# A change to a kernel

A Trainium2 kernel in raw Bass for eight cores. Each change is traced through the code before it is run; then its result is given, and at the end why.

## The inputs

From the reference program:

~~~python
kernel_name = 'mk_seq_preln_d1_jaxref_1024_5deb16'
def setup_inputs(seed: int = 0):
    np.random.seed(seed)
    _w = jnp.asarray
    def _L0_attn_setup():
        import jax, jax.numpy as jnp
        import numpy as np
        HEAD_SIZE = 64
        key = jax.random.key(seed)
        ks = jax.random.split(key, 5)
        B, N, D, H, E, O = (2, 2048, 1024, 16, HEAD_SIZE, 1024)
        return {'query': jax.random.normal(ks[0], (B, N, D), dtype=jnp.float32), 'Wq': jax.random.normal(ks[1], (H, D, E), dtype=jnp.float32) / np.sqrt(D), 'Wk': jax.random.normal(ks[2], (H, D, E), dtype=jnp.float32) / np.sqrt(D), 'Wv': jax.random.normal(ks[3], (H, D, E), dtype=jnp.float32) / np.sqrt(D), 'Wp': jax.random.normal(ks[4], (H * E, O), dtype=jnp.float32) / np.sqrt(H * E), 'bp': jnp.zeros((O,), dtype=jnp.float32)}
    _L0_attn_in = _L0_attn_setup()
    def _L0_ffn_setup():
        import jax, jax.numpy as jnp
        import numpy as np
        THRESHOLD = 0.1
        key = jax.random.key(seed)
        k1, k2, k3 = jax.random.split(key, 3)
        B, S, D, E = (4, 4096, 1024, 8)
        inputs = jax.random.normal(k1, (B, S, D), dtype=jnp.float32)
        gate_w = jax.random.normal(k2, (D, E), dtype=jnp.float32) * 0.02
        gate_b = jnp.zeros((E,), dtype=jnp.float32)
        expert_w = jax.random.normal(k3, (E, D, D), dtype=jnp.float32) * 0.02
        expert_b = jnp.zeros((E, D), dtype=jnp.float32)
        return {'inputs': inputs, 'gate_w': gate_w, 'gate_b': gate_b, 'expert_w': expert_w, 'expert_b': expert_b}
    _L0_ffn_in = _L0_ffn_setup()
    _d = {
        "L0_attn_query": _L0_attn_in["query"],
        "L0_attn_Wq": _L0_attn_in["Wq"],
        "L0_attn_Wk": _L0_attn_in["Wk"],
        "L0_attn_Wv": _L0_attn_in["Wv"],
        "L0_attn_Wp": _L0_attn_in["Wp"],
        "L0_attn_bp": _L0_attn_in["bp"],
        "L0_ffn_gate_w": _L0_ffn_in["gate_w"],
        "L0_ffn_gate_b": _L0_ffn_in["gate_b"],
        "L0_ffn_expert_w": _L0_ffn_in["expert_w"],
        "L0_ffn_expert_b": _L0_ffn_in["expert_b"],
    }
    _x0 = _d["L0_attn_query"]
    _d["L0_attn_query"] = jax.random.normal(jax.random.fold_in(jax.random.key(seed), 1), (4, 4096, 1024), dtype=_x0.dtype)
    del _x0
    return _d
~~~

## The kernel

This version passes the check below. Parts that the changes do not touch are left out, as marked.

~~~python
import numpy as np
from contextlib import ExitStack
import concourse.bass as bass
import concourse.mybir as mybir
from concourse.bass_utils import run_bass_kernel_spmd
F32 = mybir.dt.float32
BF16 = mybir.dt.bfloat16
AF = mybir.ActivationFunctionType
ALU = mybir.AluOpType
AX = mybir.AxisListType.X
CFG_FULL = dict(D=1024, H=16, NSEQ=4096, QH=2048, NE=8)
def build_program(cfg):
    D, H, NSEQ, QH, NE = (cfg[k] for k in ("D", "H", "NSEQ", "QH", "NE"))
    DC = D // 128
    NP = H // 2
    NT = QH // 128
    TB = 512
    NTB = NSEQ // TB
    NQB = QH // TB
    NCH = NSEQ // 128
    NB = NP * NQB
    NS = NB * NCH
    NTASK = NE * 2
    NOST = 4
    NEST = 4
    nc = bass.Bass(trn_type="TRN2", target_bir_lowering=False)
    def dram_in(name, shape):
        return nc.dram_tensor(name, shape, F32, kind="ExternalInput").ap()
# ... lines 29 to 33 left out
    bp = dram_in("bp", [1, D])
# ... lines 35 to 37 left out
    be = dram_in("be", [NE, D])
    idn = dram_in("idn", [128, 128])
    sel = dram_in("sel", [128, 128])
    y = nc.dram_tensor("y", [QH, D], F32, kind="ExternalOutput").ap()
    Kd = nc.dram_tensor("Kd", [NP, 128, 2, NSEQ], BF16, kind="Internal").ap()
    Qd = nc.dram_tensor("Qd", [NP, 128, 2, QH], BF16, kind="Internal").ap()
    Vd = nc.dram_tensor("Vd", [NP, 128, NCH, 256], BF16, kind="Internal").ap()
    es = ExitStack()
    with es:
        def sb(name, shape, dt=F32):
            return es.enter_context(nc.sbuf_tensor(name, shape, dt))
        ident = sb("ident", [128, 128])
# ... lines 50 to 56 left out
        gwh = sb("gwh", [128, DC * NE], BF16)
        gwl = sb("gwl", [128, DC * NE], BF16)
        gbr = sb("gbr", [128, NE])
        s_all = sb("s_all", [128, NT * NE])
        gsc = sb("gsc", [128, 6 * NE + 8])
        sTb = sb("sTb", [8, 128])
        base = (nc.sbuf_base + 63) // 64 * 64
        K1 = 1024
        def at(name, off, shape, dt=F32):
            return nc.alloc_sbuf_tensor_at(name, shape, dt, offset=base + off)
# ... lines 67 to 75 left out
        oh = at("oh", 104 * K1, [128, NP * QH], BF16)
        ol = at("ol", 136 * K1, [128, NP * QH], BF16)
        wph = at("wph", 168 * K1, [128, DC * D], BF16)
        wpl = at("wpl", 184 * K1, [128, DC * D], BF16)
# ... lines 80 to 89 left out
        wst = [at("wst%d" % i, 184 * K1 + 4 * K1 * i, [128, D]) for i in range(2)]
        ost = [at("ost%d" % i, 192 * K1 + 2 * K1 * i, [128, 2 * TB], BF16) for i in range(NOST)]
        acc = at("acc", 0, [128, NT * D])
        bpr = at("bpr", 64 * K1, [128, D])
        weh = [at("weh0", 70 * K1, [128, DC * TB], BF16), at("weh1", 168 * K1, [128, DC * TB], BF16)]
        wel = [at("wel0", 78 * K1, [128, DC * TB], BF16), at("wel1", 176 * K1, [128, DC * TB], BF16)]
        est = [at("est%d" % i, 86 * K1 + 2 * K1 * i, [128, TB]) for i in range(NEST)]
        ln2 = at("ln2", 94 * K1, [128, D])
        besb = at("besb", 98 * K1, [NE, D])
        xh2 = at("xh2", 104 * K1, [128, DC * QH], BF16)
        xl2 = at("xl2", 136 * K1, [128, DC * QH], BF16)
        def psum(on, name, w):
            return on.enter_context(nc.psum_tensor(name, [128, w], F32))
# ... lines 103 to 114 left out
            psP = [psum(e1, "psP%d" % i, 1024) for i in range(2)]
        def sm(name):
            return es.enter_context(nc.semaphore(name))
        tTr, tG, tS, tP, tB, tPj, tX, tGm, tSt, tBe, tY = (
            sm(n) for n in ("tTr", "tG", "tS", "tP", "tB", "tPj", "tX", "tGm", "tSt", "tBe", "tY"))
        aRs, aHi, aW, aG, aE, aD, aO, aWp, aGe, aSc, aEw = (
            sm(n) for n in ("aRs", "aHi", "aW", "aG", "aE", "aD", "aO", "aWp", "aGe", "aSc", "aEw"))
        vIn, vSt, vLn, vLo, vW, vG, vP, vR, vN, vO, vWp = (
            sm(n) for n in ("vIn", "vSt", "vLn", "vLo", "vW", "vG", "vP", "vR", "vN", "vO", "vWp"))
        vX, vZ, vNm, vS, vBe, vEw, vY = (sm(n) for n in ("vX", "vZ", "vNm", "vS", "vBe", "vEw", "vY"))
        dC, dP0, dP7, dBp, dBe, dO = (sm(n) for n in ("dC", "dP0", "dP7", "dBp", "dBe", "dO"))
        dX = [sm("dX%d" % i) for i in range(2)]
        dW = [sm("dW%d" % i) for i in range(2)]
# ... lines 128 to 134 left out
        def gens(tb):
            out = [("k", p) for p in range(NP)]
            if tb < NQB:
                out += [("q", p) for p in range(NP)]
            return out + [("v", (h, t)) for h in range(2) for t in range(4)]
        def first_gen(tb):
            return 24 * min(tb, NQB) + 16 * max(tb - NQB, 0)
        NG = first_gen(NTB)
        NLN = NSEQ // 128
        def side(tb, j):
            return (4 * (tb + 1) + j // 4, j % 4) if tb + 1 < NTB and j < 16 else (None, None)
        def weight_chunk(tb, j):
            return 8 + j if tb == 0 and j < 16 else None
        WSRC = [wk] * 8 + [wq] * 8 + [wv] * 8
        WHI = [wkh] * 8 + [wqh] * 8 + [wvh] * 8
        WLO = [wkl] * 8 + [wql] * 8 + [wvl] * 8
        def wcols(q):
            c = q % 8
            return slice(c * D, (c + 1) * D)
        def xt_half(buf, L, h):
            return bass.AP(buf[(L // 4) % 2], h * 4 * TB + (L % 4) * 128, [[DC * TB, 128], [TB, 4], [1, 128]])
        def x2_half(buf, t, h):
            return bass.AP(buf, h * 4 * QH + t * 128, [[DC * QH, 128], [QH, 4], [1, 128]])
        def out_parts(g, kind):
            o = ost[g % NOST]
            if kind == "v":
                return tuple(bass.AP(o, z * 128, [[2 * TB, 128], [256, 4], [1, 128]]) for z in range(2))
            return o[:, 0:TB], o[:, TB:2 * TB]
        def ph(b, s):
            return pb[b][:, s * 1024 + 1:(s + 1) * 1024:2]
        def steps_after(B):
            return (B + 1) * NCH
        DRIP = 8
        DW_ = TB // DRIP
        def sync_prog(e):
            def x_tile(L):
                if L >= 2:
                    e.wait_ge(vLn, L - 1)
                e.dma_start(xst[L % 2][:, :], xin[L * 128:(L + 1) * 128, :]).then_inc(dX[L % 2], 16)
            def w_chunk(q):
                c = q % 8
                if q >= 2:
                    e.wait_ge(vW, q - 1)
                e.dma_start(wst[q % 2][:, :], WSRC[q][c * 128:(c + 1) * 128, :]).then_inc(dW[q % 2], 16)
            x_tile(0)
            w_chunk(0)
            e.dma_start(ident[:, :], idn[:, :]).then_inc(dC, 16)
            x_tile(1)
            w_chunk(1)
            e.dma_start(selm[:, :], sel[:, :]).then_inc(dC, 16)
            e.dma_start(gstg[:, :].rearrange("p (c g) -> p c g", c=DC),
                        gw[:, :].rearrange("(c dp) g -> dp c g", dp=128)).then_inc(dC, 16)
            e.dma_start(gbr[:, :], gb[:, :].broadcast_to([128, NE])).then_inc(dC, 16)
            x_tile(2)
            w_chunk(2)
            w_chunk(3)
            x_tile(3)
            for q in range(4, 8):
                w_chunk(q)
            def first_pair(tb, sem):
                e.dma_start(kb[0][:, :].rearrange("p (z n) -> p z n", z=2)[:, :, tb * TB:(tb + 1) * TB],
                            Kd[0, :, :, tb * TB:(tb + 1) * TB]).then_inc(sem, 16)
                e.dma_start(vb[0][:, tb * 1024:(tb + 1) * 1024].rearrange("p (c f) -> p c f", c=4),
                            Vd[0, :, tb * 4:(tb + 1) * 4, :]).then_inc(sem, 16)
            def stored(g):
                for s in range(NOST):
                    n = (g - s) // NOST + 1
                    if n > 0:
                        e.wait_ge(dS[s], 16 * n)
# ... lines 204 to 226 left out
            def q_block(B):
                p, qb = divmod(B, NQB)
                b = B % 3
                if B >= 3:
                    e.wait_ge(tS, (B - 2) * NCH)
                e.dma_start(qb_[b][:, :].rearrange("p (z n) -> p z n", z=2),
                            Qd[p, :, :, qb * TB:(qb + 1) * TB]).then_inc(dQ[b], 16)
            stored(first_gen(NQB) - 1)
            q_block(0)
            q_block(1)
            stored(NG - 5)
            first_pair(NTB - 1, dP7)
            stored(NG - 1)
            nwp = 0
            for B in range(NB):
                p, qb = divmod(B, NQB)
                if qb == 0 and p + 1 < NP:
                    if p == 0:
                        e.wait_ge(tG, NG)
                    else:
                        e.wait_ge(tP, NQB * NCH * p)
                    e.dma_start(kb[(p + 1) % 2][:, :].rearrange("p (z n) -> p z n", z=2),
                                Kd[p + 1, :, :, :]).then_inc(dKV[(p + 1) % 2], 16)
# ... lines 250 to 259 left out
            def res_tile(t):
                e.dma_start(acc[:, t * D:(t + 1) * D], xin[t * 128:(t + 1) * 128, :]).then_inc(dR[t // 8], 16)
            e.wait_ge(tP, NQB * NCH * (NP - 1))
            for t in range(8):
                res_tile(t)
            e.wait_ge(tS, NS)
            e.dma_start(bpr[:, :], bp[:, :].broadcast_to([128, D])).then_inc(dBp, 16)
            e.wait_ge(tP, NS)
            for t in range(8, NT):
                res_tile(t)
            def expert_chunk(ti, c):
                ei, h = divmod(ti, 2)
                n = ti * DC + c
                if n >= NEST:
                    e.wait_ge(vEw, n - NEST + 1)
                e.dma_start(est[n % NEST][:, :], we[ei, c * 128:(c + 1) * 128, h * TB:(h + 1) * TB]).then_inc(dE[n % NEST], 16)
            for c in range(NEST):
                expert_chunk(0, c)
            e.wait_ge(vO, NB)
            e.dma_start(besb[:, :], be[:, :]).then_inc(dBe, 16)
            for c in range(NEST, DC):
                expert_chunk(0, c)
            for ti in range(1, NTASK):
                for c in range(DC):
                    expert_chunk(ti, c)
                    if ti == NTASK - 1:
# ... lines 286 to 291 left out
        def y_tile(e, ti, t):
            h = ti % 2
            e.wait_ge(vY, ti * NT + t + 1)
            e.dma_start(y[t * 128:(t + 1) * 128, h * TB:(h + 1) * TB],
                        acc[:, t * D + h * TB:t * D + (h + 1) * TB]).then_inc(dO, 16)
        def tensor_prog(e):
            def mm3(out, lh, ll, rh, rl, start, stop):
                e.matmul(out, lh, rh, start=start, stop=False)
                e.matmul(out, lh, rl, start=False, stop=False)
                return e.matmul(out, ll, rh, start=False, stop=stop)
# ... lines 302 to 390 left out
            def spread(B):
                e.wait_ge(aD, B + 1)
                if B >= 1:
                    e.wait_ge(vR, DRIP * B)
                e.matmul(psB[:, :], selm[:, :], den[:, :], start=True, stop=True).then_inc(tB, 1)
            def attend(k):
                for n in (2 * k, 2 * k + 1):
                    values(n)
                for n in (2 * k, 2 * k + 1):
                    sums(n)
# ... lines 401 to 412 left out
            def project_out(t):
                ps = psP[t % 2]
                if t >= 2:
                    e.wait_ge(vX, t - 1)
                else:
                    e.wait_ge(aE, NS)
                if t == 0:
                    e.wait_ge(vWp, 16)
                if t % 4 == 0:
                    e.wait_ge(vO, NB - NQB + t // 4 + 1)
                for p in range(NP):
                    os = slice(p * QH + t * 128, p * QH + (t + 1) * 128)
                    for h in range(2):
                        ws = slice(p * D + h * TB, p * D + (h + 1) * TB)
                        r = mm3(ps[:, h * TB:(h + 1) * TB], oh[:, os], ol[:, os], wph[:, ws], wpl[:, ws],
                                p == 0, p == NP - 1)
                r.then_inc(tPj, 1)
            def transposes2(t):
                L = NLN + t
                e.wait_ge(vLn, L + 1)
                if t >= 1:
                    e.wait_ge(vLo, 2 * L)
                else:
                    e.wait_ge(vN, NB)
                for h in range(2):
                    for j in range(4):
                        c = h * 4 + j
                        r = e.transpose(psX[:, c * 128:(c + 1) * 128], ln2[:, c * 128:(c + 1) * 128], ident[:, :])
                    r.then_inc(tTr, 1)
            def gate(t):
                e.wait_ge(vLo, 2 * (NLN + t + 1))
                if t >= 1:
                    e.wait_ge(vZ, t)
                if t >= 2:
                    e.wait_ge(aSc, t - 1)
                else:
                    e.wait_ge(aD, NB)
                for c in range(DC):
                    xs = slice(c * QH + t * 128, c * QH + (t + 1) * 128)
                    r = mm3(psM[:, 0:NE], xh2[:, xs], xl2[:, xs], gwh[:, c * NE:(c + 1) * NE],
                            gwl[:, c * NE:(c + 1) * NE], c == 0, c == DC - 1)
                r.then_inc(tGm, 1)
            def gates_turned(t):
                e.wait_ge(vS, t + 1)
                e.wait_ge(vZ, min(t + 2, NT))
                e.transpose(psM[0:NE, 128:256], s_all[:, t * NE:(t + 1) * NE], ident[:, :]).then_inc(tSt, 1)
            def expert_bias(t, h):
                if h == 0:
                    e.wait_ge(aSc, t + 1)
                    e.wait_ge(dBe, 16)
                if 2 * t + h > 0:
                    e.wait_ge(vBe, 2 * t + h)
                else:
                    e.wait_ge(vR, DRIP * NB)
                e.matmul(psE[:, :], sTb[0:NE, :], besb[0:NE, h * TB:(h + 1) * TB],
                         start=True, stop=True).then_inc(tBe, 1)
            def expert_tile(ti, t):
                sl = ti % 2
                n = ti * NT + t
                out = psP[(n // 2) % 2][:, (n % 2) * 512:(n % 2 + 1) * 512]
                if n >= 4:
                    e.wait_ge(vY, n - 3)
                else:
                    e.wait_ge(vX, NT)
                if t == 0:
                    e.wait_ge(vEw, DC * (ti + 1))
                if ti == 0:
                    e.wait_ge(vLo, 2 * (NLN + t + 1))
                for c in range(DC):
                    xs = slice(c * QH + t * 128, c * QH + (t + 1) * 128)
                    ws = slice(c * TB, (c + 1) * TB)
                    r = mm3(out, xh2[:, xs], xl2[:, xs], weh[sl][:, ws], wel[sl][:, ws], c == 0, c == DC - 1)
                r.then_inc(tY, 1)
            for i in range(NT + 4):
                if i < NT:
                    project_out(i)
                else:
                    expert_tile(0, i - NT)
                if 4 <= i:
                    gates_turned(i - 4)
                    expert_bias(i - 4, 0)
                if 1 <= i <= NT:
                    transposes2(i - 1)
                if 4 <= i:
                    expert_bias(i - 4, 1)
                if 2 <= i <= NT + 1:
                    gate(i - 2)
            for n in range(4, NTASK * NT):
                expert_tile(n // NT, n % NT)
        def scalar_prog(a):
            def root(L):
                a.wait_ge(vSt, L + 1)
                a.activation(stats[:, 3:4], stats[:, 2:3], AF.Sqrt).then_inc(aRs, 1)
            def upper(L):
                for h in range(2):
                    a.wait_ge(tTr, 2 * L + h + 1)
                    a.copy(xt_half(xth, L, h), psT[L % 2][:, h * 512:(h + 1) * 512]).then_inc(aHi, 1)
            def weight(q):
                a.wait_ge(dW[q % 2], 16 * (q // 2 + 1))
                a.copy(WHI[q][:, wcols(q)], wst[q % 2][:, :]).then_inc(aW, 1)
            for q in range(2):
                weight(q)
# ... lines 515 to 518 left out
                    weight(q)
            a.wait_ge(dC, 64)
            a.copy(gwh[:, :], gstg[:, :]).then_inc(aW, 1)
            for tb in range(NTB):
                for j, (kind, k) in enumerate(gens(tb)):
                    g = first_gen(tb) + j
                    q = weight_chunk(tb, j)
                    if q is not None:
                        weight(q)
                    hi, _ = out_parts(g, kind)
                    a.wait_ge(tG, g + 1)
                    if g >= NOST:
                        a.wait_ge(dS[g % NOST], 16 * (g // NOST))
                    src = psG[g % 4][:, :]
                    if kind == "v":
                        src = src.rearrange("t (p f) -> t p f", p=4)
                    a.copy(hi, src).then_inc(aG, 1)
                    L, phase = side(tb, j)
                    if phase == 0:
# ... lines 538 to 542 left out
            def expo(n):
                a.wait_ge(tS, n + 1)
                if n >= 4:
                    a.wait_ge(tP, n - 3)
                a.activation(pb[n % 4].bitcast(F32)[:, :], psS[n % 2][:, :], AF.Exp,
                             bias=negs[:, 0:1], scale=0.125).then_inc(aE, 1)
            def take_sums(B):
                a.wait_ge(tP, steps_after(B))
                if B >= 1:
                    a.wait_ge(tB, B)
                a.copy(den[:, :], psD[:, :]).then_inc(aD, 1)
            def out_upper(B):
                p, qb = divmod(B, NQB)
                a.wait_ge(vN, B + 1)
                a.copy(oh[:, p * QH + qb * TB:p * QH + (qb + 1) * TB], onr[:, :]).then_inc(aO, 1)
            def proj_weight(i):
                c, h = divmod(i, 2)
                a.wait_ge(dWp[i % 2], 16 * (i // 2 + 1))
                a.copy(wph[:, c * D + h * TB:c * D + (h + 1) * TB], wpst[i % 2][:, :]).then_inc(aWp, 1)
# ... lines 562 to 574 left out
            def upper2(t):
                for h in range(2):
                    a.wait_ge(tTr, 2 * (NLN + t) + h + 1)
                    if h == 0:
                        a.wait_ge(tPj, t + 1)
                    a.copy(x2_half(xh2, t, h), psX[:, h * 512:(h + 1) * 512]).then_inc(aHi, 1)
            def gate_exp(t):
                a.wait_ge(vNm, t + 1)
                a.activation(gsc[:, NE:2 * NE], gsc[:, 0:NE], AF.Exp,
                             bias=gsc[:, 6 * NE:6 * NE + 1], scale=1.0).then_inc(aGe, 1)
            def gates_out(t):
                a.wait_ge(tSt, t + 1)
                if t >= 1:
                    a.wait_ge(tBe, 2 * t)
                a.copy(sTb[0:NE, :], psM[0:NE, 128:256]).then_inc(aSc, 1)
            def expert_weight(ti, c):
                n = ti * DC + c
                sl = ti % 2
                a.wait_ge(dE[n % NEST], 16 * (n // NEST + 1))
                if c == 0:
                    if ti == 0:
                        a.wait_ge(tP, NS)
                    elif ti == 1:
                        a.wait_ge(tPj, NT)
                    else:
                        a.wait_ge(tY, NT * (ti - 1))
                a.copy(weh[sl][:, c * TB:(c + 1) * TB], est[n % NEST][:, :]).then_inc(aEw, 1)
            for i in range(NT + 4):
                if i < NT:
                    root(NLN + i)
                if 4 <= i:
                    gates_out(i - 4)
                if 1 <= i <= NT:
                    upper2(i - 1)
                if 2 <= i <= NT + 1:
                    gate_exp(i - 2)
                if i < DC:
                    expert_weight(0, i)
            for ti in range(1, NTASK):
                for c in range(DC):
                    expert_weight(ti, c)
        def vector_prog(v):
            def statistics(L, x):
                for h in range(2):
                    v.bn_stats(bst[:, 6 * h:6 * h + 6], x[:, h * 512:(h + 1) * 512])
                v.drain()
                v.bn_aggr(stats[:, 0:2], bst[:, :])
                v.drain()
                v.tensor_add(stats[:, 4:5], stats[:, 1:2], eps[:, :])
                v.drain()
                v.reciprocal(stats[:, 2:3], stats[:, 4:5]).then_inc(vSt, 1)
            def normalize(L, x, out):
                v.wait_ge(aRs, L + 1)
                v.scalar_tensor_tensor(stats[:, 5:6], stats[:, 0:1], -1.0, stats[:, 3:4], ALU.mult, ALU.mult)
                v.drain()
                v.tensor_scalar(out, x, stats[:, 3:4], stats[:, 5:6], ALU.mult, ALU.add).then_inc(vLn, 1)
            def stats_x(L):
                v.wait_ge(dX[L % 2], 16 * (L // 2 + 1))
                v.drain()
                statistics(L, xst[L % 2][:, :])
            def norm_x(L):
                if L >= 2:
                    v.wait_ge(tTr, 2 * (L - 1))
                normalize(L, xst[L % 2][:, :], lnx[L % 2][:, :])
            def lower(L):
                for h in range(2):
                    v.wait_ge(aHi, 2 * L + h + 1)
                    v.tensor_tensor(xt_half(xtl, L, h), psT[L % 2][:, h * 512:(h + 1) * 512],
                                    xt_half(xth, L, h), ALU.subtract).then_inc(vLo, 1)
            def weight(q):
                v.wait_ge(aW, q + 1 if q < 8 else q + 2)
                v.tensor_tensor(WLO[q][:, wcols(q)], wst[q % 2][:, :], WHI[q][:, wcols(q)],
                                ALU.subtract).then_inc(vW, 1)
            v.memset(eps[:, :], 1e-5)
            v.memset(negs[:, :], -16.0)
            v.memset(ones[:, :], 1.0).then_inc(vIn, 1)
            for q in range(2):
                weight(q)
            for L in range(4):
# ... lines 654 to 656 left out
                for q in (2 + 2 * L, 3 + 2 * L) if L < 3 else ():
                    weight(q)
            v.wait_ge(aW, 9)
            v.tensor_tensor(gwl[:, :], gstg[:, :], gwh[:, :], ALU.subtract)
            for tb in range(NTB):
                for j, (kind, k) in enumerate(gens(tb)):
                    g = first_gen(tb) + j
                    q = weight_chunk(tb, j)
# ... lines 665 to 668 left out
                    if kind == "v":
                        src = src.rearrange("t (p f) -> t p f", p=4)
                    v.wait_ge(aG, g + 1)
                    v.tensor_tensor(lo, src, hi, ALU.subtract).then_inc(vG, 1)
                    L, phase = side(tb, j)
                    if phase == 0:
# ... lines 675 to 679 left out
            def split(n):
                b = n % 4
                v.wait_ge(aE, n + 1)
                v.tensor_tensor(pl[b][:, :], pb[b].bitcast(F32)[:, :], pb[b][:, 1:2048:2],
                                ALU.subtract).then_inc(vP, 1)
            def invert(B, i):
                if i == 0:
                    v.wait_ge(tB, B + 1)
                v.reciprocal(rec[:, i * DW_:(i + 1) * DW_], psB[:, i * DW_:(i + 1) * DW_]).then_inc(vR, 1)
            def scale_out(B):
                v.drain()
                if B >= 1:
                    v.wait_ge(aO, B)
                v.tensor_tensor(onr[:, :], psO[B % 2][:, :], rec[:, :], ALU.mult).then_inc(vN, 1)
            def out_lower(B):
                p, qb = divmod(B, NQB)
                os = slice(p * QH + qb * TB, p * QH + (qb + 1) * TB)
                v.wait_ge(aO, B + 1)
                v.tensor_tensor(ol[:, os], onr[:, :], oh[:, os], ALU.subtract).then_inc(vO, 1)
            def proj_weight(i):
                c, h = divmod(i, 2)
                ws = slice(c * D + h * TB, c * D + (h + 1) * TB)
                v.wait_ge(aWp, i + 1)
                v.tensor_tensor(wpl[:, ws], wpst[i % 2][:, :], wph[:, ws], ALU.subtract).then_inc(vWp, 1)
            for n in range(NS):
                B, c = divmod(n, NCH)
# ... lines 706 to 716 left out
                invert(NB - 1, i)
            scale_out(NB - 1)
            out_lower(NB - 1)
            def add_bias(t):
                if t == 0:
                    v.wait_ge(dBp, 16)
                if t % 8 == 0:
                    v.wait_ge(dR[t // 8], 16 * 8)
                o = acc[:, t * D:(t + 1) * D]
                v.tensor_tensor(o, o, bpr[:, :], ALU.add)
            def add_proj(t):
                o = acc[:, t * D:(t + 1) * D]
                v.wait_ge(tPj, t + 1)
                v.drain()
                v.tensor_tensor(o, o, psP[t % 2][:, :], ALU.add).then_inc(vX, 1)
            def lower2(t):
                for h in range(2):
                    v.wait_ge(aHi, 2 * (NLN + t) + h + 1)
                    v.tensor_tensor(x2_half(xl2, t, h), psX[:, h * 512:(h + 1) * 512], x2_half(xh2, t, h),
                                    ALU.subtract).then_inc(vLo, 1)
            Z, E_, G_, K_, W_, S_ = 0, NE, 2 * NE, 3 * NE, 4 * NE, 6 * NE
            def gate_max(t):
                v.wait_ge(tGm, t + 1)
                v.tensor_add(gsc[:, Z:Z + NE], psM[:, 0:NE], gbr[:, :]).then_inc(vZ, 1)
                v.drain()
                v.reduce_max(gsc[:, S_:S_ + 1], gsc[:, Z:Z + NE], axis=AX, negate=True).then_inc(vNm, 1)
            def gate_weights(t):
                v.wait_ge(aGe, t + 1)
                v.reduce_sum(gsc[:, S_ + 1:S_ + 2], gsc[:, E_:E_ + NE], axis=AX)
                v.drain()
                v.reciprocal(gsc[:, S_ + 2:S_ + 3], gsc[:, S_ + 1:S_ + 2])
                v.drain()
                v.tensor_scalar(gsc[:, G_:G_ + NE], gsc[:, E_:E_ + NE], gsc[:, S_ + 2:S_ + 3], None, ALU.mult)
                v.drain()
                v.tensor_single_scalar(gsc[:, K_:K_ + NE], gsc[:, G_:G_ + NE], 0.1, ALU.is_ge)
                v.drain()
                v.tensor_mul(gsc[:, W_:W_ + NE], gsc[:, G_:G_ + NE], gsc[:, K_:K_ + NE])
                v.drain()
                v.reduce_sum(gsc[:, S_ + 3:S_ + 4], gsc[:, W_:W_ + NE], axis=AX)
                v.drain()
                v.reciprocal(gsc[:, S_ + 4:S_ + 5], gsc[:, S_ + 3:S_ + 4])
                v.drain()
                v.tensor_scalar(s_all[:, t * NE:(t + 1) * NE], gsc[:, W_:W_ + NE],
                                gsc[:, S_ + 4:S_ + 5], None, ALU.mult).then_inc(vS, 1)
            def add_expert_bias(t, h):
                o = acc[:, t * D + h * TB:t * D + (h + 1) * TB]
                v.wait_ge(tBe, 2 * t + h + 1)
                v.tensor_tensor(o, o, psE[:, :], ALU.add).then_inc(vBe, 1)
            def expert_weight(ti, c):
                n = ti * DC + c
                sl = ti % 2
                v.wait_ge(aEw, n + 1)
                v.tensor_tensor(wel[sl][:, c * TB:(c + 1) * TB], est[n % NEST][:, :],
                                weh[sl][:, c * TB:(c + 1) * TB], ALU.subtract).then_inc(vEw, 1)
            def add_expert(ti, t):
                ei, h = divmod(ti, 2)
                n = ti * NT + t
                o = acc[:, t * D + h * TB:t * D + (h + 1) * TB]
                v.wait_ge(tY, n + 1)
                v.scalar_tensor_tensor(o, psP[(n // 2) % 2][:, (n % 2) * 512:(n % 2 + 1) * 512],
                                       s_all[:, t * NE + ei:t * NE + ei + 1], o,
                                       ALU.mult, ALU.add).then_inc(vY, 1)
            for t in range(2):
                add_bias(t)
            for i in range(NT + 4):
                if i < NT:
                    if i + 2 < NT:
                        add_bias(i + 2)
                    add_proj(i)
                    v.drain()
                    statistics(NLN + i, acc[:, i * D:(i + 1) * D])
                    if i >= 1:
                        v.wait_ge(tTr, 2 * (NLN + i))
                    normalize(NLN + i, acc[:, i * D:(i + 1) * D], ln2[:, :])
                else:
                    add_expert(0, i - NT)
                if 4 <= i:
                    add_expert_bias(i - 4, 0)
                if 1 <= i <= NT:
                    lower2(i - 1)
                if 4 <= i:
                    add_expert_bias(i - 4, 1)
                if 3 <= i <= NT + 2:
                    gate_weights(i - 3)
                if 2 <= i <= NT + 1:
                    gate_max(i - 2)
                if i < DC:
                    expert_weight(0, i)
            for n in range(4, NTASK * NT):
                ti, t = divmod(n, NT)
                add_expert(ti, t)
                if ti == 0 and t == 4:
                    for c in range(5):
                        expert_weight(1, c)
                elif ti + 1 < NTASK and t < DC:
                    expert_weight(ti + 1, t)
        block.sync(sync_prog)
        block.tensor(tensor_prog)
# ... lines 815 to 817 left out
def _prep_inputs(cfg, L0_attn_query, Wq, Wk, Wv, Wp, bp, gate_w, gate_b,
                 expert_w, expert_b):
    D, H, NSEQ, QH, NE = (cfg["D"], cfg["H"], cfg["NSEQ"], cfg["QH"], cfg["NE"])
    NP = H // 2
    x = np.ascontiguousarray(np.asarray(L0_attn_query, dtype=np.float32))
    B = x.shape[0]
# ... lines 824 to 861 left out
def kernel(L0_attn_query, L0_attn_Wq, L0_attn_Wk, L0_attn_Wv, L0_attn_Wp,
# ... lines 863 to 870 left out
    B, NSEQ, D, QH = 4, cfg["NSEQ"], cfg["D"], cfg["QH"]
# ... lines 872 to 877 left out
~~~

## The check

Each version is built for the chip and then run in the instruction-level simulator with its race detector on. The run must end, and the outputs must be finite and agree with the reference within bounds. A version can fail by a data race, a semaphore race, a deadlock, NaN or inf, wrong values, a read of memory that it has not written, or a refusal by the build. The simulator fills memory that was never written with NaN and refuses most reads of bytes that still belong to an earlier tile.

## Change 1, to the kernel above

~~~diff
--- before.py
+++ after.py
@@ -58,8 +58,11 @@
         gwl = sb("gwl", [128, DC * NE], BF16)
         gbr = sb("gbr", [128, NE])
         s_all = sb("s_all", [128, NT * NE])
-        gsc = sb("gsc", [128, 6 * NE + 8])
-        sTb = sb("sTb", [8, 128])
+        gex = sb("gex", [128, NT * NE])
+        gkp = sb("gkp", [128, NT * NE])
+        gsm = sb("gsm", [128, 4 * NT])
+        onesk = sb("onesk", [128, 128], BF16)
+        identb = sb("identb", [128, 128], BF16)
         base = (nc.sbuf_base + 63) // 64 * 64
         K1 = 1024
         def at(name, off, shape, dt=F32):
@@ -90,12 +93,17 @@
         wst = [at("wst%d" % i, 184 * K1 + 4 * K1 * i, [128, D]) for i in range(2)]
         ost = [at("ost%d" % i, 192 * K1 + 2 * K1 * i, [128, 2 * TB], BF16) for i in range(NOST)]
         acc = at("acc", 0, [128, NT * D])
-        bpr = at("bpr", 64 * K1, [128, D])
+        bp32 = at("bp32", 64 * K1, [128, D])
+        bph = at("bph", 68 * K1, [128, D], BF16)
+        bpk = at("bpk", 200 * K1, [128, D], BF16)
         weh = [at("weh0", 70 * K1, [128, DC * TB], BF16), at("weh1", 168 * K1, [128, DC * TB], BF16)]
         wel = [at("wel0", 78 * K1, [128, DC * TB], BF16), at("wel1", 176 * K1, [128, DC * TB], BF16)]
         est = [at("est%d" % i, 86 * K1 + 2 * K1 * i, [128, TB]) for i in range(NEST)]
-        ln2 = at("ln2", 94 * K1, [128, D])
-        besb = at("besb", 98 * K1, [NE, D])
+        ln2 = [at("ln2%d" % i, 94 * K1 + 4 * K1 * i, [128, D]) for i in range(2)]
+        be32 = at("be32", 184 * K1, [128, D])
+        bek = at("bek", 188 * K1, [128, D], BF16)
+        s128 = at("s128", 190 * K1, [128, NT * 128], BF16)
+        sT = at("sT", 194 * K1, [128, NT * 128], BF16)
         xh2 = at("xh2", 104 * K1, [128, DC * QH], BF16)
         xl2 = at("xl2", 136 * K1, [128, DC * QH], BF16)
         def psum(on, name, w):
@@ -115,13 +123,14 @@
             psP = [psum(e1, "psP%d" % i, 1024) for i in range(2)]
         def sm(name):
             return es.enter_context(nc.semaphore(name))
-        tTr, tG, tS, tP, tB, tPj, tX, tGm, tSt, tBe, tY = (
-            sm(n) for n in ("tTr", "tG", "tS", "tP", "tB", "tPj", "tX", "tGm", "tSt", "tBe", "tY"))
-        aRs, aHi, aW, aG, aE, aD, aO, aWp, aGe, aSc, aEw = (
-            sm(n) for n in ("aRs", "aHi", "aW", "aG", "aE", "aD", "aO", "aWp", "aGe", "aSc", "aEw"))
+        tTr, tG, tS, tP, tB, tPj, tGm, tSt, tBe, tY = (
+            sm(n) for n in ("tTr", "tG", "tS", "tP", "tB", "tPj", "tGm", "tSt", "tBe", "tY"))
+        aRs, aHi, aW, aG, aE, aD, aO, aWp, aGe, aSc, aEw, aBp, aBe = (
+            sm(n) for n in ("aRs", "aHi", "aW", "aG", "aE", "aD", "aO", "aWp", "aGe", "aSc", "aEw", "aBp", "aBe"))
         vIn, vSt, vLn, vLo, vW, vG, vP, vR, vN, vO, vWp = (
             sm(n) for n in ("vIn", "vSt", "vLn", "vLo", "vW", "vG", "vP", "vR", "vN", "vO", "vWp"))
-        vX, vZ, vNm, vS, vBe, vEw, vY = (sm(n) for n in ("vX", "vZ", "vNm", "vS", "vBe", "vEw", "vY"))
+        vX, vZ, vS, vSh, vBp, vBk, vBe, vEw, vY = (
+            sm(n) for n in ("vX", "vZ", "vS", "vSh", "vBp", "vBk", "vBe", "vEw", "vY"))
         dC, dP0, dP7, dBp, dBe, dO = (sm(n) for n in ("dC", "dP0", "dP7", "dBp", "dBe", "dO"))
         dX = [sm("dX%d" % i) for i in range(2)]
         dW = [sm("dW%d" % i) for i in range(2)]
@@ -185,6 +194,8 @@
             e.dma_start(gstg[:, :].rearrange("p (c g) -> p c g", c=DC),
                         gw[:, :].rearrange("(c dp) g -> dp c g", dp=128)).then_inc(dC, 16)
             e.dma_start(gbr[:, :], gb[:, :].broadcast_to([128, NE])).then_inc(dC, 16)
+            for r in (0, 32):
+                e.dma_start(bp32[r:r + 1, :], bp[:, :]).then_inc(dBp, 16)
             x_tile(2)
             w_chunk(2)
             w_chunk(3)
@@ -232,6 +243,7 @@
                 e.dma_start(qb_[b][:, :].rearrange("p (z n) -> p z n", z=2),
                             Qd[p, :, :, qb * TB:(qb + 1) * TB]).then_inc(dQ[b], 16)
             stored(first_gen(NQB) - 1)
+            e.wait_ge(vBp, 1)
             q_block(0)
             q_block(1)
             stored(NG - 5)
@@ -262,8 +274,6 @@
             e.wait_ge(tP, NQB * NCH * (NP - 1))
             for t in range(8):
                 res_tile(t)
-            e.wait_ge(tS, NS)
-            e.dma_start(bpr[:, :], bp[:, :].broadcast_to([128, D])).then_inc(dBp, 16)
             e.wait_ge(tP, NS)
             for t in range(8, NT):
                 res_tile(t)
@@ -275,10 +285,11 @@
                 e.dma_start(est[n % NEST][:, :], we[ei, c * 128:(c + 1) * 128, h * TB:(h + 1) * TB]).then_inc(dE[n % NEST], 16)
             for c in range(NEST):
                 expert_chunk(0, c)
-            e.wait_ge(vO, NB)
-            e.dma_start(besb[:, :], be[:, :]).then_inc(dBe, 16)
             for c in range(NEST, DC):
                 expert_chunk(0, c)
+            e.wait_ge(tPj, NT)
+            for r in (0, 32, 64):
+                e.dma_start(be32[r:r + NE, :], be[:, :]).then_inc(dBe, 16)
             for ti in range(1, NTASK):
                 for c in range(DC):
                     expert_chunk(ti, c)
@@ -424,8 +435,11 @@
                     os = slice(p * QH + t * 128, p * QH + (t + 1) * 128)
                     for h in range(2):
                         ws = slice(p * D + h * TB, p * D + (h + 1) * TB)
-                        r = mm3(ps[:, h * TB:(h + 1) * TB], oh[:, os], ol[:, os], wph[:, ws], wpl[:, ws],
-                                p == 0, p == NP - 1)
+                        mm3(ps[:, h * TB:(h + 1) * TB], oh[:, os], ol[:, os], wph[:, ws], wpl[:, ws],
+                            p == 0, False)
+                for h in range(2):
+                    r = e.matmul(ps[:, h * TB:(h + 1) * TB], onesk[:, :], bpk[:, h * TB:(h + 1) * TB],
+                                 start=False, stop=True)
                 r.then_inc(tPj, 1)
             def transposes2(t):
                 L = NLN + t
@@ -437,34 +451,34 @@
                 for h in range(2):
                     for j in range(4):
                         c = h * 4 + j
-                        r = e.transpose(psX[:, c * 128:(c + 1) * 128], ln2[:, c * 128:(c + 1) * 128], ident[:, :])
+                        r = e.transpose(psX[:, c * 128:(c + 1) * 128], ln2[t % 2][:, c * 128:(c + 1) * 128],
+                                        ident[:, :])
                     r.then_inc(tTr, 1)
             def gate(t):
                 e.wait_ge(vLo, 2 * (NLN + t + 1))
-                if t >= 1:
-                    e.wait_ge(vZ, t)
-                if t >= 2:
-                    e.wait_ge(aSc, t - 1)
-                else:
+                if t == 0:
                     e.wait_ge(aD, NB)
                 for c in range(DC):
                     xs = slice(c * QH + t * 128, c * QH + (t + 1) * 128)
-                    r = mm3(psM[:, 0:NE], xh2[:, xs], xl2[:, xs], gwh[:, c * NE:(c + 1) * NE],
+                    r = mm3(psM[:, t * NE:(t + 1) * NE], xh2[:, xs], xl2[:, xs], gwh[:, c * NE:(c + 1) * NE],
                             gwl[:, c * NE:(c + 1) * NE], c == 0, c == DC - 1)
                 r.then_inc(tGm, 1)
             def gates_turned(t):
-                e.wait_ge(vS, t + 1)
-                e.wait_ge(vZ, min(t + 2, NT))
-                e.transpose(psM[0:NE, 128:256], s_all[:, t * NE:(t + 1) * NE], ident[:, :]).then_inc(tSt, 1)
-            def expert_bias(t, h):
-                if h == 0:
-                    e.wait_ge(aSc, t + 1)
-                    e.wait_ge(dBe, 16)
-                if 2 * t + h > 0:
-                    e.wait_ge(vBe, 2 * t + h)
+                if t == 0:
+                    e.wait_ge(vSh, 1)
+                if t >= 2:
+                    e.wait_ge(aSc, t - 1)
+                e.matmul(psM[:, 128 + (t % 2) * 128:256 + (t % 2) * 128], s128[:, t * 128:(t + 1) * 128],
+                         identb[:, :], start=True, stop=True).then_inc(tSt, 1)
+            def expert_bias(h, t):
+                n = h * NT + t
+                if n == 0:
+                    e.wait_ge(aSc, NT)
+                    e.wait_ge(vBk, 2)
+                    e.wait_ge(vR, DRIP * NB)
                 else:
-                    e.wait_ge(vR, DRIP * NB)
-                e.matmul(psE[:, :], sTb[0:NE, :], besb[0:NE, h * TB:(h + 1) * TB],
+                    e.wait_ge(vBe, n)
+                e.matmul(psE[:, :], sT[:, t * 128:(t + 1) * 128], bek[:, h * TB:(h + 1) * TB],
                          start=True, stop=True).then_inc(tBe, 1)
             def expert_tile(ti, t):
                 sl = ti % 2
@@ -473,7 +487,7 @@
                 if n >= 4:
                     e.wait_ge(vY, n - 3)
                 else:
-                    e.wait_ge(vX, NT)
+                    e.wait_ge(vX, NT - 1 + n // 2)
                 if t == 0:
                     e.wait_ge(vEw, DC * (ti + 1))
                 if ti == 0:
@@ -483,22 +497,22 @@
                     ws = slice(c * TB, (c + 1) * TB)
                     r = mm3(out, xh2[:, xs], xl2[:, xs], weh[sl][:, ws], wel[sl][:, ws], c == 0, c == DC - 1)
                 r.then_inc(tY, 1)
-            for i in range(NT + 4):
+            for i in range(NT + 2):
                 if i < NT:
                     project_out(i)
                 else:
                     expert_tile(0, i - NT)
-                if 4 <= i:
-                    gates_turned(i - 4)
-                    expert_bias(i - 4, 0)
                 if 1 <= i <= NT:
                     transposes2(i - 1)
-                if 4 <= i:
-                    expert_bias(i - 4, 1)
-                if 2 <= i <= NT + 1:
+                if i >= 2:
                     gate(i - 2)
-            for n in range(4, NTASK * NT):
-                expert_tile(n // NT, n % NT)
+            for n in range(2, NTASK * NT):
+                ti, t = divmod(n, NT)
+                expert_tile(ti, t)
+                if ti == 1:
+                    gates_turned(t)
+                elif ti in (2, 3):
+                    expert_bias(ti - 2, t)
         def scalar_prog(a):
             def root(L):
                 a.wait_ge(vSt, L + 1)
@@ -519,6 +533,10 @@
                     weight(q)
             a.wait_ge(dC, 64)
             a.copy(gwh[:, :], gstg[:, :]).then_inc(aW, 1)
+            a.wait_ge(dBp, 32)
+            for r in (0, 32):
+                a.copy(bph[r:r + 1, :], bp32[r:r + 1, :]).then_inc(aBp, 1)
+            a.copy(identb[:, :], ident[:, :]).then_inc(aBp, 1)
             for tb in range(NTB):
                 for j, (kind, k) in enumerate(gens(tb)):
                     g = first_gen(tb) + j
@@ -578,15 +596,18 @@
                     if h == 0:
                         a.wait_ge(tPj, t + 1)
                     a.copy(x2_half(xh2, t, h), psX[:, h * 512:(h + 1) * 512]).then_inc(aHi, 1)
-            def gate_exp(t):
-                a.wait_ge(vNm, t + 1)
-                a.activation(gsc[:, NE:2 * NE], gsc[:, 0:NE], AF.Exp,
-                             bias=gsc[:, 6 * NE:6 * NE + 1], scale=1.0).then_inc(aGe, 1)
+            def gate_exp():
+                a.wait_ge(vZ, 1)
+                a.activation(gex[:, :], gkp[:, :], AF.Exp).then_inc(aGe, 1)
             def gates_out(t):
                 a.wait_ge(tSt, t + 1)
-                if t >= 1:
-                    a.wait_ge(tBe, 2 * t)
-                a.copy(sTb[0:NE, :], psM[0:NE, 128:256]).then_inc(aSc, 1)
+                a.copy(sT[:, t * 128:(t + 1) * 128],
+                       psM[:, 128 + (t % 2) * 128:256 + (t % 2) * 128]).then_inc(aSc, 1)
+            def bias_upper():
+                a.wait_ge(dBe, 48)
+                a.wait_ge(vBk, 1)
+                for r in (0, 32, 64):
+                    a.copy(bek[r:r + NE, :], be32[r:r + NE, :]).then_inc(aBe, 1)
             def expert_weight(ti, c):
                 n = ti * DC + c
                 sl = ti % 2
@@ -599,18 +620,22 @@
                     else:
                         a.wait_ge(tY, NT * (ti - 1))
                 a.copy(weh[sl][:, c * TB:(c + 1) * TB], est[n % NEST][:, :]).then_inc(aEw, 1)
-            for i in range(NT + 4):
+            for i in range(NT + 1):
                 if i < NT:
                     root(NLN + i)
-                if 4 <= i:
-                    gates_out(i - 4)
-                if 1 <= i <= NT:
+                if i >= 1:
                     upper2(i - 1)
-                if 2 <= i <= NT + 1:
-                    gate_exp(i - 2)
                 if i < DC:
                     expert_weight(0, i)
-            for ti in range(1, NTASK):
+            gate_exp()
+            bias_upper()
+            for c in range(DC):
+                expert_weight(1, c)
+            for t in range(NT):
+                gates_out(t)
+                if t < DC:
+                    expert_weight(2, t)
+            for ti in range(3, NTASK):
                 for c in range(DC):
                     expert_weight(ti, c)
         def vector_prog(v):
@@ -647,6 +672,8 @@
                                 ALU.subtract).then_inc(vW, 1)
             v.memset(eps[:, :], 1e-5)
             v.memset(negs[:, :], -16.0)
+            v.memset(onesk[:, :], 1.0)
+            v.memset(bpk[:, :], 0.0)
             v.memset(ones[:, :], 1.0).then_inc(vIn, 1)
             for q in range(2):
                 weight(q)
@@ -658,6 +685,10 @@
                     weight(q)
             v.wait_ge(aW, 9)
             v.tensor_tensor(gwl[:, :], gstg[:, :], gwh[:, :], ALU.subtract)
+            v.wait_ge(aBp, 3)
+            v.drain()
+            v.tensor_copy(bpk[0:1, :], bph[0:1, :])
+            v.tensor_tensor(bpk[32:33, :], bp32[32:33, :], bph[32:33, :], ALU.subtract).then_inc(vBp, 1)
             for tb in range(NTB):
                 for j, (kind, k) in enumerate(gens(tb)):
                     g = first_gen(tb) + j
@@ -717,50 +748,62 @@
                 invert(NB - 1, i)
             scale_out(NB - 1)
             out_lower(NB - 1)
-            def add_bias(t):
-                if t == 0:
-                    v.wait_ge(dBp, 16)
+            def add_proj(t):
+                o = acc[:, t * D:(t + 1) * D]
                 if t % 8 == 0:
                     v.wait_ge(dR[t // 8], 16 * 8)
-                o = acc[:, t * D:(t + 1) * D]
-                v.tensor_tensor(o, o, bpr[:, :], ALU.add)
-            def add_proj(t):
-                o = acc[:, t * D:(t + 1) * D]
                 v.wait_ge(tPj, t + 1)
-                v.drain()
                 v.tensor_tensor(o, o, psP[t % 2][:, :], ALU.add).then_inc(vX, 1)
             def lower2(t):
                 for h in range(2):
                     v.wait_ge(aHi, 2 * (NLN + t) + h + 1)
                     v.tensor_tensor(x2_half(xl2, t, h), psX[:, h * 512:(h + 1) * 512], x2_half(xh2, t, h),
                                     ALU.subtract).then_inc(vLo, 1)
-            Z, E_, G_, K_, W_, S_ = 0, NE, 2 * NE, 3 * NE, 4 * NE, 6 * NE
-            def gate_max(t):
-                v.wait_ge(tGm, t + 1)
-                v.tensor_add(gsc[:, Z:Z + NE], psM[:, 0:NE], gbr[:, :]).then_inc(vZ, 1)
-                v.drain()
-                v.reduce_max(gsc[:, S_:S_ + 1], gsc[:, Z:Z + NE], axis=AX, negate=True).then_inc(vNm, 1)
-            def gate_weights(t):
-                v.wait_ge(aGe, t + 1)
-                v.reduce_sum(gsc[:, S_ + 1:S_ + 2], gsc[:, E_:E_ + NE], axis=AX)
-                v.drain()
-                v.reciprocal(gsc[:, S_ + 2:S_ + 3], gsc[:, S_ + 1:S_ + 2])
-                v.drain()
-                v.tensor_scalar(gsc[:, G_:G_ + NE], gsc[:, E_:E_ + NE], gsc[:, S_ + 2:S_ + 3], None, ALU.mult)
-                v.drain()
-                v.tensor_single_scalar(gsc[:, K_:K_ + NE], gsc[:, G_:G_ + NE], 0.1, ALU.is_ge)
-                v.drain()
-                v.tensor_mul(gsc[:, W_:W_ + NE], gsc[:, G_:G_ + NE], gsc[:, K_:K_ + NE])
-                v.drain()
-                v.reduce_sum(gsc[:, S_ + 3:S_ + 4], gsc[:, W_:W_ + NE], axis=AX)
-                v.drain()
-                v.reciprocal(gsc[:, S_ + 4:S_ + 5], gsc[:, S_ + 3:S_ + 4])
-                v.drain()
-                v.tensor_scalar(s_all[:, t * NE:(t + 1) * NE], gsc[:, W_:W_ + NE],
-                                gsc[:, S_ + 4:S_ + 5], None, ALU.mult).then_inc(vS, 1)
-            def add_expert_bias(t, h):
+            def by_tile(x, k=0):
+                return bass.AP(x, k * NT, [[4 * NT, 128], [1, NT], [0, NE]])
+            def grid(x):
+                return x[:, :].rearrange("p (t g) -> p t g", t=NT)
+            def gate_logits():
+                v.wait_ge(tGm, NT)
+                v.tensor_tensor(grid(gkp), psM[:, 0:NT * NE].rearrange("p (t g) -> p t g", t=NT),
+                                bass.AP(gbr, 0, [[NE, 128], [0, NT], [1, NE]]), ALU.add)
+                v.drain()
+                v.reduce_max(gsm[:, 0:NT], grid(gkp), axis=AX)
+                v.drain()
+                v.tensor_tensor(grid(gkp), grid(gkp), by_tile(gsm), ALU.subtract).then_inc(vZ, 1)
+            def gate_weights():
+                v.wait_ge(aGe, 1)
+                v.reduce_sum(gsm[:, 0:NT], grid(gex), axis=AX)
+                v.drain()
+                v.reciprocal(gsm[:, NT:2 * NT], gsm[:, 0:NT])
+                v.drain()
+                v.tensor_tensor(grid(gex), grid(gex), by_tile(gsm, 1), ALU.mult)
+                v.drain()
+                v.tensor_single_scalar(gkp[:, :], gex[:, :], 0.1, ALU.is_ge)
+                v.drain()
+                v.tensor_tensor(gkp[:, :], gkp[:, :], gex[:, :], ALU.mult)
+                v.drain()
+                v.reduce_sum(gsm[:, 2 * NT:3 * NT], grid(gkp), axis=AX)
+                v.drain()
+                v.reciprocal(gsm[:, 3 * NT:4 * NT], gsm[:, 2 * NT:3 * NT])
+                v.drain()
+                v.tensor_tensor(grid(s_all), grid(gkp), by_tile(gsm, 3), ALU.mult).then_inc(vS, 1)
+            def gate_parts():
+                def part(r):
+                    return bass.AP(s128, r, [[NT * 128, 128], [128, NT], [1, NE]])
+                v.tensor_copy(part(0), grid(s_all))
+                v.tensor_copy(part(32), grid(s_all))
+                v.drain()
+                v.tensor_tensor(part(64), grid(s_all), part(0), ALU.subtract).then_inc(vSh, 1)
+            def bias_lower():
+                v.wait_ge(aBe, 3)
+                v.tensor_tensor(bek[32:32 + NE, :], be32[32:32 + NE, :], bek[32:32 + NE, :],
+                                ALU.subtract).then_inc(vBk, 1)
+            def add_expert_bias(h, t):
+                n = h * NT + t
                 o = acc[:, t * D + h * TB:t * D + (h + 1) * TB]
-                v.wait_ge(tBe, 2 * t + h + 1)
+                v.wait_ge(tBe, n + 1)
+                v.drain()
                 v.tensor_tensor(o, o, psE[:, :], ALU.add).then_inc(vBe, 1)
             def expert_weight(ti, c):
                 n = ti * DC + c
@@ -776,39 +819,32 @@
                 v.scalar_tensor_tensor(o, psP[(n // 2) % 2][:, (n % 2) * 512:(n % 2 + 1) * 512],
                                        s_all[:, t * NE + ei:t * NE + ei + 1], o,
                                        ALU.mult, ALU.add).then_inc(vY, 1)
-            for t in range(2):
-                add_bias(t)
-            for i in range(NT + 4):
+            for i in range(NT + 1):
                 if i < NT:
-                    if i + 2 < NT:
-                        add_bias(i + 2)
                     add_proj(i)
                     v.drain()
                     statistics(NLN + i, acc[:, i * D:(i + 1) * D])
-                    if i >= 1:
-                        v.wait_ge(tTr, 2 * (NLN + i))
-                    normalize(NLN + i, acc[:, i * D:(i + 1) * D], ln2[:, :])
-                else:
-                    add_expert(0, i - NT)
-                if 4 <= i:
-                    add_expert_bias(i - 4, 0)
-                if 1 <= i <= NT:
+                    if i >= 2:
+                        v.wait_ge(tTr, 2 * (NLN + i - 1))
+                    normalize(NLN + i, acc[:, i * D:(i + 1) * D], ln2[i % 2][:, :])
+                if i >= 1:
                     lower2(i - 1)
-                if 4 <= i:
-                    add_expert_bias(i - 4, 1)
-                if 3 <= i <= NT + 2:
-                    gate_weights(i - 3)
-                if 2 <= i <= NT + 1:
-                    gate_max(i - 2)
                 if i < DC:
                     expert_weight(0, i)
-            for n in range(4, NTASK * NT):
+            v.wait_ge(tPj, NT)
+            v.memset(s128[:, :], 0.0)
+            v.memset(bek[:, :], 0.0).then_inc(vBk, 1)
+            gate_logits()
+            gate_weights()
+            for n in range(NTASK * NT):
                 ti, t = divmod(n, NT)
                 add_expert(ti, t)
-                if ti == 0 and t == 4:
-                    for c in range(5):
-                        expert_weight(1, c)
-                elif ti + 1 < NTASK and t < DC:
+                if n == 8:
+                    gate_parts()
+                    bias_lower()
+                if ti in (2, 3):
+                    add_expert_bias(ti - 2, t)
+                if ti + 1 < NTASK and t < DC:
                     expert_weight(ti + 1, t)
         block.sync(sync_prog)
         block.tensor(tensor_prog)
~~~

### Trace

**Step 1. The diff in order.**
- SBUF names: `gsc` and `sTb` go; `gex`, `gkp`, `gsm`, `onesk`, `identb` come.
- Overlays: `bp32` 64K, `bph` 68K, `bpk` 200K; `ln2` becomes two buffers at 94K and 98K; `be32` 184K, `bek` 188K, `s128` 190K, `sT` 194K; `bpr` and `besb` go.
- Semaphores: `vNm`, `tX` go; `aBp`, `aBe`, `vSh`, `vBp`, `vBk` come.
- sync: two early `bp32` loads (`dBp` to 32), a `vBp` wait before `q_block(0)`, three `be32` loads after `tPj` NT.
- tensor: bias matmul in `project_out`; `gate` writes `psM[:, t*NE:...]`; `gates_turned` alternates two `psM` halves; `expert_bias` moves to tasks 2 and 3; `expert_tile` waits `NT - 1 + n // 2`.
- scalar: bias copies, one `gate_exp`, `gates_out` into `sT`, `bias_upper`.
- vector: the per-tile gate chain becomes one batch (`gate_logits`, `gate_weights`), then `gate_parts`, `bias_lower`; all `add_expert` calls follow the batch.

**Step 2. Space and overlays.** `bpk` is 1024 bf16, 200K to 202K above `base`. `s128` is 2048 × 2 bytes, 190K to 194K, and `sT` is 194K to 198K. `be32`, `bek`, `s128` and `sT` lie inside `wpl` (184K to 200K), whose last reader is `project_out(15)`; their writers follow `tPj` = 16, by `e.wait_ge(tPj, NT)` on sync and `v.wait_ge(tPj, NT)` on vector. `ln2[1]` covers exactly the old `besb` bytes. The layout lines 67 to 75 and 80 to 89 are left out, so the early tenant of 64K to 70K cannot be named; the new `vBp` wait before `q_block` covers a later query buffer there. The total cannot be formed.

**Step 3. The projection bias.** Do rows 0 and 32 of `bpk` hold the bias in two parts? ACT copies `bph` rows after `dBp` = 32 and ends with `aBp` = 3. Vector waits `aBp` 3, drains, copies row 0 and writes row 32 as fp32 minus bf16. Other rows are zero from the memset. `onesk` times `bpk` sums high plus low into every output row, with `start=False, stop=True` closing each half. The vector inputs start on one partition, 32. This is sound.

**Step 4. `psP` reuse.** For n = 0 and 1, `psP[0]` was last read by `add_proj(14)`, so `vX` = 15 is needed and `NT - 1 + 0` gives 15. For n = 2 and 3, `psP[1]` needs `add_proj(15)`, and the wait is 16. The counts agree.

**Step 5. Can the new waits close a cycle?** `gate_logits` needs `tGm` 16, reached at tensor i = 17 after tiles (0,0) and (0,1). Those need `vX` 15, `vEw` 8 and `vLo`, all from the vector loop before the batch. `gate_exp` follows `vZ`; `bias_upper` needs `dBe` 48 and `vBk` 1, whose producers precede. Vector reaches n = 8 with `aBe` 3 available, then `vSh` lets `gates_turned(0)` run after tile 16, which needs only `vY` 13. No cycle appears in the printed lines.

**Step 6. The expert-bias arithmetic.** `sT` rows 0, 32 and 64 carry s_hi, s_hi, s_lo; `bek` rows carry b_hi, b_lo, b_hi. The product is the usual three terms and the memsets zero the rest. `bias_lower` waits `aBe` 3 and then works in place on one range. The values agree.

**Step 7. `s_all` from the batch to the first `add_expert`.** The last vector instruction of the batch is
`v.tensor_tensor(grid(s_all), grid(gkp), by_tile(gsm, 3), ALU.mult).then_inc(vS, 1)`.
The next vector lines, at n = 0, are `v.wait_ge(tY, n + 1)` and a `scalar_tensor_tensor` that takes `s_all[:, t * NE + ei:...]`, column 0, as its per-partition scalar.

Does anything make that write visible to the read? No `v.drain()` stands between, though every dependent pair inside `gate_weights` has one. The Trainium skill's VectorE page says that the pipeline flush does not make a same-engine read-after-write safe, and names a `[P,1]` value used as the next op's scalar operand as read stale.

Could `tY` ≥ 1 carry the order? `tY` = 1 comes from `expert_tile(0, 0)`, which waits `vX` 15, `vEw` 8 and `vLo`, each incremented before the batch. No printed line waits on `vS`: its old waiter, `e.wait_ge(vS, t + 1)`, was removed. So `tY` can be 1 before `gate_weights` starts and says nothing about `s_all`. In fact tile (0,0) precedes `gate(14)` on the tensor queue, and `gate_logits` needs `gate(15)`, so the wait is already met by then.

Did the earlier order protect this read? There `gate_weights(0)` ran at i = 3 and its reader at i = 16, with many drains between. For tile 15, `tY` 16 followed a tensor wait on `vY` 12, a later vector completion. Both covers are lost at n = 0.

For n = 1 to 3 the tile still waits only on `vX`, so the `tY` wait again gives no order. From n = 4 the tile waits `vY` n - 3, which does follow the batch. The first read is unordered on every schedule: a data race.

**Step 8. `psM` halves.** `gates_turned(t)` writes `psM` columns 128 + (t % 2) × 128, after `aSc` ≥ t - 1. For t = 1 there is no `aSc` wait; for t = 5, `aSc` 4 covers `gates_out(3)` but not `gates_out(4)`, which reads the other half. Are the halves in separate banks? Columns 128 to 384 in fp32 are bytes 512 to 1536, inside one 2 KiB bank if `psM` starts on one, as its left-out allocation would have to show.

Could another chain order them? Tile (1,5) waits `vY` 18, which is `add_expert(1,1)`; the vector instructions before it include `expert_weight(2,0)`, so only `gates_out(0)` is covered. The Trainium skill's PSUM page says a TensorE write and a ScalarE read of one bank and quadrant collide even on disjoint columns. The removed `vZ` and `aSc` waits kept such pairs apart. The 24 matmuls of the intervening expert tile make an overlap unlikely in time, but nothing orders the pair. This is a second fault of the same kind, met later.

**Step 9. Remaining places.** `add_expert_bias` drains after its wait, so `acc` from `add_expert` is settled. `gate_parts` at n = 8 reads `s_all` after the `vY` chain, and its own drain separates `part(0)` from the subtraction. `psE` is handed over by `vBe` n, with `vR` for n = 0. `ln2[i % 2]` is reused after `tTr` 2 × (NLN + i - 1), which covers transposes of tile i - 2. These close.

**Step 10. Forecast.** Step 7 ranks first: it is present on every schedule and is met at n = 0 of the expert loop. Step 8 follows in task 1 and has the same class. No build refusal or cycle is visible in the printed lines. The version is expected to fail with a data race on `s_all` between the end of `gate_weights` and `add_expert(0, 0)`.

Verdict before the run: it fails with a data race (chance of passing: 8 in 100).

### Result

The version failed with a data race.

~~~text
RaceCondition: Single-core race (core 0)
READ(s_all) without proper synchronization with prior op WRITE(s_all) which is DVE instruction #2021, but this READ is only synchronized with DVE instructions through #2020.
Prior Instruction I-40215 : DVE TensorTensor out=[dt.float32@s_all_set:[[128, 128], [1, 128]]] in=[dt.float32@gkp_set:[[128, 128], [1, 128]], dt.float32@gsm_set+48:[[64, 128], [1, 16], [0, 8]]] op=AluOpType.mult  update:S[vS]++1
Current Instruction I-40217 : DVE TensorScalarPtr out=[dt.float32@acc_87_set:[[16384, 128], [1, 512]]] in=[dt.float32@psP0_set:[[1024, 128], [1, 512]], dt.float32@s_all_set:[[128, 128], [1, 1]], dt.float32@acc_87_set:[[16384, 128], [1, 512]]] op0=AluOpType.mult reverse0=False op1=AluOpType.add reverse1=False apply_transpose=False is_tensor_scalar_addr=False is_scalar_tensor_tensor=True is_tensor_tensor_scan=False negate_second_output=False  update:S[vY]++1
~~~

## Trying a fix

Step 7 found this: DVE #2021, I-40215, is the `s_all` write ending `gate_weights`, and I-40217 is `add_expert(0, 0)`, ordered only through #2020. One `v.drain()` between them is owed; step 8's unordered `psM` pair needs `aSc` >= t.

~~~diff
--- before.py
+++ after.py
@@ -467,6 +467,6 @@
                 if t == 0:
                     e.wait_ge(vSh, 1)
-                if t >= 2:
-                    e.wait_ge(aSc, t - 1)
+                if t >= 1:
+                    e.wait_ge(aSc, t)
                 e.matmul(psM[:, 128 + (t % 2) * 128:256 + (t % 2) * 128], s128[:, t * 128:(t + 1) * 128],
                          identb[:, :], start=True, stop=True).then_inc(tSt, 1)
@@ -837,4 +837,5 @@
             gate_logits()
             gate_weights()
+            v.drain()
             for n in range(NTASK * NT):
                 ti, t = divmod(n, NT)
~~~

The drain completes the `s_all` write before any `add_expert` or `gate_parts` reads it. The stronger `aSc` wait ends `gates_out(t - 1)` before `gates_turned(t)` writes `psM`. It closes no cycle: the scalar weights before that copy need vector work only up to about tile (1, t - 6), already issued. The remaining risk is a later fault in the expert-bias path or in left-out lines; the other printed handovers count out. Chance of passing: 86 in 100.

The patched version passed the check.

The pass confirms that the `v.drain()` after `gate_weights()` closes the reported race, and that the stronger wait closes no cycle in the simulated run; the patched version was not run on a chip. The drain cures the fault. The `aSc` hunk was not tested alone, so its need is not proven; it gives up the overlap of `gates_turned(t)` with `gates_out(t - 1)`. That both halves of `psM` share a bank rests on a left-out allocation.

## Why change 1 failed

The rule is the one step 7 takes from the Trainium skill's VectorE page: program order on one engine does not make a read-after-write safe. Before the change, the many drains between `gate_weights(0)` at i = 3 and its reader at i = 16 protected this read.

A chip is unclear. The page measured stale scalar operands from a `[P,1]` `tensor_reduce` result and stale tails of about 32 bf16 columns, but here column 0 is the first of 128 written. Not run on a chip.

The trace in hindsight. Step 7 decided it, with the right pair.

False side claims:
- Step 5, "which needs only `vY` 13": `expert_tile(1, 0)` also waits `vEw` 16, met at vector n = 7, so no cycle follows.
- Step 7, "still waits only on `vX`" for n = 1 to 3: those tiles also wait `vLo`, which precedes the batch, so the finding stands.

Step 8's second fault, the TensorE write beside the ScalarE read in `psM`, is not in the message and was not run alone. The patched version orders that pair: `gates_turned(t)` waits `aSc` t for every t from 1, so `gates_out(t - 1)` has ended. Step 2's query-buffer remark was a guess.

To carry over. When per-tile vector work is batched directly ahead of its consumer on the same engine, check that a drain, or a wait for a count that follows the producer's write, stands before the first read; a wait on another engine's count helps only if that count follows the write.
